# A change to a kernel

A Trainium2 kernel in raw Bass. Each change is traced through the code before it is run; then its result is given, and at the end why.

## The inputs

From the reference program:

~~~python
kernel_name = 'mk_adaln_d1_jaxref_r8_6d5e88'
~~~

The reference program's inputs, by name, type and shape:

~~~text
L0_attn_x: float32 [32, 256, 128]
L0_attn_Wq1: float32 [128, 128]
L0_attn_bq1: float32 [128]
L0_attn_Wk1: float32 [128, 128]
L0_attn_bk1: float32 [128]
L0_attn_Wk2: float32 [128, 128]
L0_attn_bk2: float32 [128]
L0_attn_Wproj: float32 [128, 128]
L0_attn_bproj: float32 [128]
L0_ffn_centroids: float32 [8, 128]
L0_ffn_ln_g: float32 [8, 128]
L0_ffn_ln_b: float32 [8, 128]
L0_ffn_W1: float32 [8, 128, 512]
L0_ffn_b1: float32 [8, 512]
L0_ffn_W2: float32 [8, 512, 128]
L0_ffn_b2: float32 [8, 128]
L0_c: float32 [32, 128]
L0_wmod: float32 [128, 768]
~~~

## The kernel

This version passes the check below. Parts that the changes do not touch are left out, as marked.

~~~python
from contextlib import ExitStack
import numpy as np
import concourse.bass as bass
from concourse import mybir
P = 128
F32 = mybir.dt.float32
BF16 = mybir.dt.bfloat16
I32 = mybir.dt.int32
ALU = mybir.AluOpType
ACT = mybir.ActivationFunctionType
AX = mybir.AxisListType
LN_EPS = 1e-5
CUM_EPS = 1e-6
MA_SLOPE = 0.02
MA_K = 0.02
LN_SCALE = 2.0 ** -44
LN_SHIFT = -44 * 0.6931471805599453
def build_block(nc, x, Wq1, bq1, Wk1, bk1, Wk2, bk2, Wproj, bproj, centroids, ln_g, ln_b,
                W1, b1, W2, b2, cond, wmod, out):
    B, L, D = x.shape
    E, _, F = W1.shape
    T = B * L
    NT = T // P
    CS = 2
    CT = CS * L
    CN = CT // P
    NC = T // CT
    GT = 2 * CN
    LP = L + 1
    FT = 2 * P
    FS = FT // P
    NJ = T // FT + E - 1
# ... lines 33 to 38 stand in the diff
    assert D == P and NC % 2 == 0 and B == 32
    xt = x.rearrange("b l d -> (b l) d").rearrange("(t p) d -> p t d", p=P)
    ot = out.rearrange("b l d -> (b l) d").rearrange("(t p) d -> p t d", p=P)
    W1f = W1.rearrange("e d f -> (e d) f")
    W2f = W2.rearrange("e f d -> (e f) d")
    rows_dram = nc.dram_tensor("expert_rows", ((E + 1) * RS, W), F32, kind="Internal").ap()
# ... lines 45 to 47 left out
    with ExitStack() as ctx:
        def sb(name, shape, dt=F32):
            return ctx.enter_context(nc.sbuf_tensor(name, shape, dt))
        def sem(name):
            return ctx.enter_context(nc.semaphore(name))
        ctx.enter_context(nc.allow_non_contiguous_dma(reason="biases are loaded as columns"))
        ctx.enter_context(nc.allow_low_precision(reason="numbers of slots are whole and below 2^24"))
        bank = [ctx.enter_context(nc.psum_tensor(f"bank{i}", [P, 512], F32)) for i in range(8)]
        ps_x, ps_q, ps_k, ps_k2, ps_proj, ps_z, ps_h, ps_gate = bank
        ident = sb("ident", [P, P])
# ... lines 58 to 68 left out
        neg_half = sb("neg_half", [P, CN])
# ... lines 70 to 72 left out
        wT = sb("wT", [P, 4, P])
        bias_raw = sb("bias_raw", [P, 3])
        bias = sb("bias", [P, 3])
        cent_raw = sb("cent_raw", [E, D])
        centT = sb("centT", [P, E])
        cond_sb = sb("cond_sb", [B, D])
# ... lines 79 to 81 left out
        wmod_sb = sb("wmod_sb", [P, 6 * D])
# ... lines 83 to 88 left out
        shared = sb("shared", [P, max(2 * B * D, NJ * FS * W)])
        wg = shared[:, 0:B * D].rearrange("p (b d) -> p b d", b=B)
        gbp_row = shared[0:1, B * D:2 * B * D].rearrange("p (b d) -> p b d", b=B)
# ... lines 92 to 97 stand in the diff
        x1_sb = sb("x1_sb", [P, 2, CN, D])
        work = sb("work", [P, 13 * 2 * CS * LP])
# ... lines 100 to 105 left out
        xh = sb("xh", [P, 2, CN, D])
        hT = carve([2, CS, LP])
        Kp = carve([2, CS, LP])
        KVp = carve([2, CS, LP])
        tq = carve([2, CS, LP])
        t2 = carve([2, CS, LP])
# ... lines 112 to 118 left out
        Mp = carve([2, CS, LP])
        Ot = sb("Ot", [P, 2, CS, L])
        zz = sb("zz", [P, 2, CN, D])
# ... lines 122 to 131 stand in the diff
        pick_c = sb("pick_c", [P, GT])
        onehot = sb("onehot", [P, GT, E], BF16)
# ... lines 134 to 137 left out
        slots = sb("slots", [P, GT], I32)
# ... lines 139 to 146 left out
        past = sb("past", [P, NJ, E])
        tile_e = sb("tile_e", [P, NJ])
        tile_ec = sb("tile_ec", [P, NJ])
# ... lines 150 to 156 stand in the diff
        mail = sb("mail", [1, 2, 2], I32)
        w1_sb = carve([2, F])
        w2_sb = carve([2, FC, D])
# ... lines 160 to 165 left out
        hid = carve([2, FC, FT])
        yT = carve([2, FT])
        u_sb = carve([2, FS, D])
# ... lines 169 to 175 stand in the diff
        s_const = sem("constants"); s_ident = sem("ident_ready"); s_iota = sem("iota_ready")
        s_pads = sem("pads_ready"); s_zero = sem("leading_columns")
# ... lines 178 to 186 stand in the diff
        s_SR = sem("SR_ready"); s_Oar = sem("Oar_ready"); s_E = sem("E_ready"); s_KE = sem("KE_ready")
        s_S2 = sem("S2_ready"); s_M = sem("M_ready"); s_O = sem("O_ready")
        s_proj = sem("proj_psum"); s_x1 = sem("x1_ready")
        s_zT = sem("zT_psum"); s_h2T = sem("h2T_ready"); s_h2 = sem("h2_psum"); s_row = sem("rows_ready")
        s_gates = sem("logits_psum"); s_oh = sem("onehot_steps"); s_ohr = sem("onehot_ready")
        s_rank = sem("rank_psum"); s_run = sem("run_steps"); s_slot = sem("slots_ready")
        s_scat = [sem(f"rows_scattered{i}") for i in range(2)]
        s_plan = sem("plan_steps"); s_planned = sem("plan_ready"); s_sel = sem("params_psum")
        s_par = sem("params_ready"); s_count = sem("counts_ready"); s_pad_out = sem("pads_out")
        s_mail = sem("mail_ready"); s_read = sem("mail_read")
        s_rin = [sem(f"rows_in{i}") for i in range(2)]
        s_win = [sem(f"expert_in{i}") for i in range(2)]
# ... lines 199 to 202 left out
        b_y = sem("b_y_psum"); b_yT = sem("b_yT_ready"); b_up = sem("b_u_psum"); b_u = sem("b_u_ready")
# ... lines 204 to 208 left out
        def alone(eng):
            eng.sem_inc(s_met[eng], 1)
        def wait(eng, s, value):
            if isinstance(value, int) and value <= 0:
                return
            eng.wait_ge(s, value)
        class At:
            def __init__(self, c, half, par):
                self.c, self.half, self.par = c, half, par
                self.fixed = isinstance(c, int)
            def __add__(self, o):
                k = self.par + o
                return At(self.c + o, self.half + k // 2, k % 2)
            def within(self, n):
                return not self.fixed or 0 <= self.c < n
        def walk(eng, first, lo, hi, last, body):
# ... lines 225 to 244 stand in the diff
            sp.dma_start(wg[:, :, :].rearrange("p b d -> p (b d)"),
                         gates_dram[0].rearrange("b d -> (b d)").partition_broadcast(P)).then_inc(s_gin, 16)
            sp.dma_start(gbp_row[:, :, :].rearrange("o b d -> o (b d)"),
                         gates_dram[2].rearrange("b d -> (b d)").partition_broadcast(1)).then_inc(s_gin, 16)
            x1t = x1_dram.rearrange("(t p) d -> p t d", p=P)
            def stream(c):
                m = c + 2
                if m.within(NC) and not (m.fixed and m.c < 2):
                    wait(sp, sA["norm"], CN * (m.c - 1))
                    alone(sp)
                    wait(sp, s_x[m.par], 16 * m.half)
                    alone(sp)
                    sp.dma_start(x_in[:, m.par, :, :], xt[:, bass.ds(m.c * CN, CN), :]).then_inc(s_x[m.par], 16)
                if c.within(NC):
                    wait(sp, s_x1, c.c - 1)
                    alone(sp)
                    wait(sp, s_xr[c.par], 16 * c.half)
                    alone(sp)
                    sp.dma_start(x_res[:, c.par, :, :], xt[:, bass.ds(c.c * CN, CN), :]).then_inc(s_xr[c.par], 16)
                o = c + (-1)
                if o.within(NC):
                    wait(sp, s_x1, o.c + 1)
                    alone(sp)
                    wait(sp, s_x1out[o.par], 16 * o.half)
                    alone(sp)
                    sp.dma_start(x1t[:, bass.ds(o.c * CN, CN), :], x1_sb[:, o.par, :, :]
                                 ).then_inc(s_x1out[o.par], 16)
            walk(sp, 0, 4, 14, NC + 1, stream)
            sp.dma_start(gb_bc[:, :, :].rearrange("p b d -> p (b d)"),
                         gates_dram[1].rearrange("b d -> (b d)").partition_broadcast(P)).then_inc(s_gbin, 16)
            sp.wait_ge(s_pads, 2)
            sp.dma_start(rows_dram[E * RS:E * RS + FT, :].rearrange("(s p) w -> p s w", p=P),
                         pad_rows[:, :, :]).then_inc(s_pad_out, 16)
            sp.wait_ge(s_count, 1)
            for e in range(E):
                end = sp.value_load(end_i[0:1, e:e + 1], min_val=e * RS, max_val=e * RS + T)
                sp.dma_start(rows_dram[bass.ds(end, FT), :].rearrange("(s p) w -> p s w", p=P),
                             pad_rows[:, :, :]).then_inc(s_pad_out, 16)
# ... lines 283 to 300 stand in the diff
            ut = u_dram.rearrange("(t p) d -> p t d", p=P)
# ... lines 302 to 307 left out
        def _(pool):
# ... lines 309 to 312 left out
            pool.memset(neg_half[:, :], -0.5).then_inc(s_const, 1)
            pool.memset(ones_row[:, :], 1.0).then_inc(s_const, 1)
            pool.memset(ones_bf[:, :], 1.0).then_inc(s_const, 1)
            pool.memset(lower[:, :], 1.0).then_inc(s_const, 1)
# ... lines 317 to 337 stand in the diff
                                 token_no[:, bass.ds(c * CN, CN)].unsqueeze(2)).then_inc(s_tok, 1)
                wait(pool, s_tok, c + 1)
# ... lines 340 to 380 stand in the diff
            pool.iota(part_i[:, :], pattern=[[0, 1]], base=0, channel_multiplier=1).then_inc(s_iota, 1)
            pool.memset(pad_rows[:, :, :], 0.0).then_inc(s_pads, 1)
            pool.wait_ge(s_pads, 1)
            pool.memset(pad_rows[:, :, D:W].bitcast(I32), T).then_inc(s_pads, 1)
# ... lines 385 to 387 left out
            pool.tensor_copy(tile_no[:, :], iota_j[:, :]).then_inc(s_iota, 1)
            pool.tensor_copy(part_no[:, :], part_i[:, :]).then_inc(s_iota, 1)
            pool.memset(run_mask[:, :].rearrange("p (e t) -> p e t", e=E)[:, :, 0:1], 0.0).then_inc(s_iota, 1)
            for e in range(E):
# ... lines 392 to 401 stand in the diff
                    alone(pool)
                    pool.tensor_copy(mail[0:1, m.par, :],
                                     plan[0:1, bass.ds(m.c, 1), :].rearrange("p o w -> p (o w)")
                                     ).then_inc(s_mail, 1)
# ... lines 406 to 430 left out
        def _(pe):
            pe.wait_ge(s_ident, 2)
            pe.wait_ge(s_w, 64)
# ... lines 434 to 439 stand in the diff
            pe.wait_ge(s_mod_in, 16)
            for n, part in enumerate((0, 1, 3, 4)):
                mm = pe.matmul(ps_k2[:, n * B:(n + 1) * B], wmod_sb[:, part * D:(part + 1) * D], condT[:, :],
                               start=True, stop=True)
            mm.then_inc(s_setup_pe, 1)
            for n, part in enumerate((2, 5)):
                mm = pe.matmul(ps_proj[0:B, n * D:(n + 1) * D], condT[:, :], wmod_sb[:, part * D:(part + 1) * D],
# ... lines 447 to 451 left out
            def ranks(g):
                wait(pe, s_ohr, g + 1)
                oh = onehot[:, :, :].rearrange("p t e -> p e t")
                pe.matmul(ps_gate[:, GT * E:2 * GT * E].rearrange("p (e t) -> p e t", e=E), lower[:, :], oh,
                          start=True, stop=True)
# ... lines 457 to 473 stand in the diff
                        s = t * P // L
                        seq = o.c * CS + s
                        dst = ps_proj[:, t * P:(t + 1) * P]
                        pe.matmul(dst, Ot[:, o.par, s, (t * P) % L:(t * P) % L + P],
                                  wg[:, bass.ds(seq, 1), :].rearrange("p o d -> p (o d)"), start=True, stop=False)
                        mm = pe.matmul(dst, ones_row[:, :],
# ... lines 480 to 494 stand in the diff
                    wait(pe, s_h2T, 2 * z.c)
# ... lines 496 to 510 stand in the diff
                        mm = pe.transpose(ps_h[:, t * P:(t + 1) * P], h2T[:, k, t * P:(t + 1) * P], ident[:, :])
                    mm.then_inc(s_h2, 1)
                    if k == 0:
                        wait(pe, s_slot, z.half)
                    for t in range(CN):
                        at = (k * CN + t) * E
                        mm = pe.matmul(ps_gate[:, at:at + E], h2T[:, k, t * P:(t + 1) * P], centT[:, :],
                                       start=True, stop=True)
# ... lines 519 to 525 stand in the diff
            mm.then_inc(s_sel, 1)
            for s in (s_x1, s_row, s_K, s_tq, s_t2):
                pe.wait_ge(s, NC)
            pe.wait_ge(s_h2T, 2 * NC)
            def expert_tile(j):
# ... lines 531 to 559 left out
                if j.within(NJ):
                    k = j.par
                    for f in range(FC):
# ... lines 563 to 566 left out
                        mm = pe.matmul((ps_q, ps_k)[k][:, 0:FT], w2_sb[:, k, f, :], hid[:, k, f, :],
                                       start=(f == 0), stop=(f == FC - 1))
                    mm.then_inc(b_y, 1)
# ... lines 570 to 592 stand in the diff
            act.wait_ge(s_setup_act, 6)
            def chunk(c):
                n = c + 1
                if n.within(NC):
                    if n.fixed and n.c == 0:
                        act.wait_ge(s_modw, 4)
                    wait(act, s_xT, n.c + 1)
                    wait(act, s_O, n.c - 1)
                    for s in range(CS):
# ... lines 602 to 617 stand in the diff
                    wait(act, s_gates, z.c - 1)
                    for s in range(CS):
# ... lines 620 to 637 stand in the diff
                                   ACT.Copy).then_inc(s_row, 1)
            walk(act, *A_SPAN, chunk)
            act.wait_ge(s_sel, 1)
            act.activation(par[:, :, :], ps_x[:, 0:NV * NJ].rearrange("p (v j) -> p v j", v=NV),
                           ACT.Copy).then_inc(s_par, 1)
# ... lines 643 to 659 stand in the diff
                    wait(act, b_y, j.c - 1)
                    for f in range(2):
                        a = act.activation(hid[:, k, f, :], ps_proj[:, f * FT:(f + 1) * FT], ACT.Relu,
                                           bias=column(3 + f, j.c))
# ... lines 664 to 682 left out
        def _(dve):
            dve.memset(seq_mask[:, :], 1.0).then_inc(s_zero, 1)
            for k, (buf, v) in enumerate(((Kp, CUM_EPS), (KVp, 0.0))):
                dve.memset(buf[:, :, :, 0:1], v).then_inc(s_zero, 1)
            dve.memset(Ep[:, :, :, 0:2], 0.0).then_inc(s_zero, 1)
            dve.memset(Mp[:, :, :, 1:2], 0.0).then_inc(s_zero, 1)
# ... lines 689 to 706 stand in the diff
                dve.tensor_reduce(top[:, :], lg, AX.X, ALU.max).then_inc(s_oh, 1)
# ... lines 708 to 720 left out
            def slots_of(g):
                n = GT * E
                wait(dve, s_rank, g + 1)
                dve.tensor_copy(run_in[:, :, 0:1], run_out[:, :, GT:GT + 1]).then_inc(s_run, 1)
                dve.tensor_copy(run_in[:, :, 1:GT + 1],
                                ps_gate[:, 2 * n:3 * n].rearrange("p (e t) -> p e t", e=E)).then_inc(s_run, 1)
                wait(dve, s_run, 5 * g + 2)
                dve.tensor_tensor_scan(run_out[:, :, :].rearrange("p e t -> p (e t)"), run_mask[:, :],
                                       run_in[:, :, :].rearrange("p e t -> p (e t)"), 0.0, ALU.mult,
                                       ALU.add).then_inc(s_run, 1)
                wait(dve, s_run, 5 * g + 3)
                dve.tensor_tensor(slot_f[:, :, :], ps_gate[:, n:2 * n].rearrange("p (e t) -> p e t", e=E),
                                  run_out[:, :, 0:GT], ALU.add).then_inc(s_run, 1)
                wait(dve, s_run, 5 * g + 4)
                dve.tensor_tensor(slot_m[:, :, :], slot_f[:, :, :], onehot[:, :, :].rearrange("p t e -> p e t"),
                                  ALU.mult).then_inc(s_run, 1)
                wait(dve, s_run, 5 * g + 5)
                for k in range(2):
                    wait(dve, s_scat[k], 16 * CN * g)
                dve.tensor_reduce(slots[:, :], slot_m[:, :, :].rearrange("p e t -> p t e"), AX.X,
                                  ALU.add).then_inc(s_slot, 1)
            def chunk(c):
                here = c.within(NC)
                k = c.par
                if here:
                    if c.fixed and c.c == 0:
                        dve.wait_ge(s_zero, 6)
                    wait(dve, s_K, c.c + 1)
# ... lines 749 to 764 stand in the diff
                    wait(dve, s_xr[o.par], 16 * (o.half + 1))
                    wait(dve, s_x1out[o.par], 16 * o.half)
# ... lines 767 to 788 stand in the diff
                    wait(dve, s_M, c.c + 1)
# ... lines 790 to 806 stand in the diff
                                  ALU.add).then_inc(s_modw, 1)
# ... lines 808 to 817 left out
            dve.wait_ge(s_gabs, 1)
# ... lines 819 to 832 stand in the diff
                step[0] += 1
                ins.then_inc(s_plan, 1)
                dve.wait_ge(s_plan, step[0])
# ... lines 836 to 852 left out
            then(dve.tensor_tensor(is_e[:, :, :], is_e[:, :, :],
                                   shift[:, :].unsqueeze(1).to_broadcast([P, NJ, E + 1]), ALU.mult))
# ... lines 855 to 862 stand in the diff
                    k = j.par
                    wait(dve, b_l1[1], j.c + 1)
                    wait(dve, b_y, j.c - 1)
# ... lines 866 to 934 left out
~~~

## The check

Each version is built for the chip and then run in the instruction-level simulator with its race detector on. The run must end, and the outputs must be finite and agree with the reference within bounds. A version can fail by a data race, a semaphore race, a deadlock, NaN or inf, wrong values, a read of memory that it has not written, or a refusal by the build. The simulator fills memory that was never written with NaN and refuses most reads of bytes that still belong to an earlier tile. The race detector takes semaphore waits and drains, with what follows from them, as order. Queue order serves between TensorE's matmuls and transposes, except in the row-tile case below; on another engine it does not order a compute instruction's write after an earlier compute instruction's read, whatever the distance. It also counts as data races, when nothing orders them, two engines on one PSUM bank and 32-partition quadrant, reads included; two matmuls from different row tiles of one tiling mode into one bank and quadrant; and two Pool instructions in which different Q7 cores both read or both write the same 16 partitions, the cores being counted from each operand's start partition. A wait on an engine's compute instruction covers its earlier compute instructions. Most reads of SBUF or PSUM bytes last written under another tensor's name are refused, padding included.

## Change 1, to the kernel above

~~~diff
--- before.py
+++ after.py
@@ -33,6 +33,7 @@
     FC = F // P
     RS = T + FT
     W = D + 1
+    AHEAD = 3
     NV = 3 + FC
     ISQ = float(D) ** -0.5
     KAPPA = MA_SLOPE * ISQ
@@ -92,6 +93,7 @@
         rows_all = shared[:, 0:NJ * FS * W].rearrange("p (j s w) -> p j s w", j=NJ, s=FS)
         gb_bc = sb("gb_bc", [P, B, D])
         lnbias = sb("lnbias", [P, 1])
+        epsv = sb("epsv", [P, 1])
         params = sb("params", [E, NV * D])
         x_in = sb("x_in", [P, 2, CN, D])
         x_res = sb("x_res", [P, 2, CN, D])
@@ -122,10 +124,10 @@
         h2T = sb("h2T", [P, 2, CT])
         rows = sb("rows", [P, 2, CN, W])
         bn = [sb(f"bn{i}", [P, 2, CN, 6]) for i in range(2)]
-        mv = [sb(f"mv{i}", [P, 2, CN, 2]) for i in range(2)]
-        veps = [sb(f"veps{i}", [P, 2, CN]) for i in range(2)]
-        rstd = [sb(f"rstd{i}", [P, 2, CN]) for i in range(2)]
-        negm = [sb(f"negm{i}", [P, 2, CN]) for i in range(2)]
+        mv = sb("mv", [P, 2, 2, CN, 2])
+        lnv = sb("lnv", [P, 2, 2, CN])
+        rstd = sb("rstd", [P, 2, 2, CN])
+        negm = sb("negm", [P, 2, CN])
         top = sb("top", [P, GT])
         is_top = sb("is_top", [P, GT, E])
         pick = sb("pick", [P, GT])
@@ -150,7 +152,7 @@
         is_e = sb("is_e", [P, NJ, E + 1])
         row_f = sb("row_f", [P, NJ])
         row_g = sb("row_g", [P, NJ])
-        plan = sb("plan", [P, NJ, 2], I32)
+        plan = sb("plan", [P, NJ + AHEAD, 2], I32)
         sel = sb("sel", [E, NJ])
         par = sb("par", [P, NV, NJ])
         used[0] = 0
@@ -169,7 +171,7 @@
         ids = sb("ids", [P, 2, FS], I32)
         uc = carve([4, GT, D])
         x1c = sb("x1c", [P, 4, GT, D])
-        s_w = sem("weights_in"); s_small = sem("small_in"); s_mod_in = sem("mod_in")
+        s_w = sem("weights_in"); s_small = sem("small_in"); s_cond = sem("cond_in"); s_mod_in = sem("mod_in")
         s_x = [sem(f"x_in{i}") for i in range(2)]
         s_xr = [sem(f"x_res{i}") for i in range(2)]
         s_x1out = [sem(f"x1_out{i}") for i in range(2)]
@@ -178,9 +180,9 @@
         s_setup_pe = sem("setup_pe"); s_setup_act = sem("setup_act"); s_modw = sem("mod_ready"); s_lnb = sem("ln_shift_ready")
         s_th = sem("cond_tanh"); s_silu = sem("cond_silu"); s_gate = sem("gate_steps"); s_gabs = sem("gate_abs"); s_ise = sem("is_expert"); s_tok = sem("token_numbers")
         s_gout = sem("gates_out"); s_gin = sem("gates_in"); s_gbin = sem("gb_in"); s_wg = sem("wg_ready")
-        names = ("bn aggr veps rstd negm norm").split()
-        sA = {n: sem("x_" + n) for n in names}
-        sB = {n: sem("z_" + n) for n in names}
+        sA = {n: sem("x_" + n) for n in ("bn", "aggr", "norm")}
+        sB = {n: sem("z_" + n) for n in ("bn", "aggr", "norm")}
+        s_lnv = sem("ln_var_ready"); s_rstd = sem("rstd_ready"); s_negm = sem("neg_mean_ready")
         s_xT = sem("xT_psum"); s_hT = sem("hT_ready"); s_qkv = sem("qkv_psum")
         s_tq = sem("tq_ready"); s_t2 = sem("t2_ready"); s_K = sem("K_ready"); s_KV = sem("KV_ready")
         s_Kc = sem("Kc_ready"); s_Sc = sem("Sc_ready"); s_ln = sem("lnK_ready"); s_R = sem("R_ready")
@@ -225,20 +227,21 @@
             for c in range(first, lo):
                 body(At(c, c // 2, c % 2))
             with eng.Fori(lo // 2, hi // 2) as i:
-                body(At(i * 2, i, 0))
-                body(At(i * 2 + 1, i, 1))
+                at = At(i * 2 + lo % 2, i, lo % 2)
+                body(at)
+                body(at + 1)
             for c in range(hi, last):
                 body(At(c, c // 2, c % 2))
-        A_SPAN = (-2, 6, 14, NC + 4)
-        B_SPAN = (-3, 4, 36, NJ + 2)
+        A_SPAN = (-3, 7, 13, NC + 5)
+        B_SPAN = (-4, 4, 36, NJ + 1)
         s_met = {eng: sem(f"met_{n}") for n, eng in (("pool", nc.gpsimd), ("dve", nc.vector), ("sp", nc.sync))}
         block = ctx.enter_context(nc.Block())
         @block.sync
         def _(sp):
+            for k in range(2):
+                sp.dma_start(x_in[:, k, :, :], xt[:, k * CN:(k + 1) * CN, :]).then_inc(s_x[k], 16)
             for n, w in enumerate((Wq1, Wk1, Wk2, Wproj)):
                 sp.dma_start(w_raw[:, n, :], w).then_inc(s_w, 16)
-            for k in range(2):
-                sp.dma_start(x_in[:, k, :, :], xt[:, k * CN:(k + 1) * CN, :]).then_inc(s_x[k], 16)
             sp.wait_ge(s_gate, 6)
             sp.dma_start(gates_dram.rearrange("g b d -> b g d"), gates[:, :, :]).then_inc(s_gout, 16)
             sp.wait_ge(s_gout, 16)
@@ -283,18 +286,27 @@
             sp.wait_ge(s_pad_out, 16 * (E + 1))
             for k in range(2):
                 sp.wait_ge(s_scat[k], 16 * NT // 2)
-            def load_tile(j):
-                sp.wait_ge(s_mail, j.c + 1)
+            def load_tile(m):
+                sp.wait_ge(s_mail, m.c + 1)
                 alone(sp)
-                r = sp.value_load(mail[0:1, j.par, 1:2], min_val=0, max_val=E * RS)
+                e = sp.value_load(mail[0:1, m.par, 0:1], min_val=0, max_val=E - 1)
+                r = sp.value_load(mail[0:1, m.par, 1:2], min_val=0, max_val=E * RS)
                 sp.sem_inc(s_read, 1)
-                alone(sp)
-                wait(sp, s_rin[j.par], 16 * j.half)
-                alone(sp)
-                sp.dma_start(rows_all[:, bass.ds(j.c, 1), :, :].rearrange("p j s w -> p (j s) w"),
-                             rows_dram[bass.ds(r, FT), :].rearrange("(s p) w -> p s w", p=P)
-                             ).then_inc(s_rin[j.par], 16)
-            walk(sp, 0, 2, 38, NJ, load_tile)
+                if m.within(NJ):
+                    wait(sp, s_rin[m.par], 16 * m.half)
+                    alone(sp)
+                    sp.dma_start(rows_all[:, bass.ds(m.c, 1), :, :].rearrange("p j s w -> p (j s) w"),
+                                 rows_dram[bass.ds(r, FT), :].rearrange("(s p) w -> p s w", p=P)
+                                 ).then_inc(s_rin[m.par], 16)
+                j = m + (-AHEAD)
+                if j.within(NJ):
+                    wait(sp, b_y, j.c - 1)
+                    alone(sp)
+                    sp.dma_start(w1_sb[:, j.par, :], W1f[bass.ds(e * D, D), :]).then_inc(s_win[j.par], 16)
+                    sp.dma_start(w2_sb[:, j.par, :, :],
+                                 W2f[bass.ds(e * F, F), :].rearrange("(k p) d -> p k d", p=P)
+                                 ).then_inc(s_win[j.par], 16)
+            walk(sp, 0, 6, 38, NJ + AHEAD, load_tile)
             for k in range(2):
                 sp.wait_ge(s_uout[k], 16 * FS * ((NJ + 1 - k) // 2))
                 sp.wait_ge(s_x1out[k], 16 * NC // 2)
@@ -317,21 +329,7 @@
             pool.wait_ge(s_const, 4)
             pool.affine_select(out=lower[:, :], in_=lower[:, :], compare_op=ALU.is_gt, fill=0.0,
                                base=0, pattern=[[1, P]], channel_multiplier=-1).then_inc(s_const, 1)
-            def rsqrt_steps(at, s, mv_t, veps_t, rstd_t, negm_t, src, dst):
-                k = at.par
-                wait(pool, s["aggr"], CN * (at.c + 1))
-                alone(pool)
-                pool.tensor_scalar(veps_t[:, k, :], mv_t[:, k, :, 1], LN_EPS, None, ALU.add).then_inc(s["veps"], 1)
-                pool.tensor_scalar(negm_t[:, k, :], mv_t[:, k, :, 0], -1.0, None, ALU.mult).then_inc(s["negm"], 1)
-                wait(pool, s["veps"], at.c + 1)
-                pool.tensor_tensor(rstd_t[:, k, :], veps_t[:, k, :], neg_half[:, :], ALU.pow).then_inc(s["rstd"], 1)
-                wait(pool, s["negm"], at.c + 1)
-                wait(pool, s["rstd"], at.c + 1)
-                alone(pool)
-                for t in range(CN):
-                    pool.tensor_scalar(dst[:, k, t, :], src(t), negm_t[:, k, t:t + 1], rstd_t[:, k, t:t + 1],
-                                       ALU.add, ALU.mult).then_inc(s["norm"], 1)
-            def scatter(c, g, first):
+            def number_rows(c, g, first):
                 wait(pool, s_scat[first], 16 * CN * g)
                 alone(pool)
                 pool.tensor_copy(rows[:, first, :, D:W].bitcast(I32),
@@ -340,41 +338,49 @@
                 wait(pool, s_row, c + 1)
                 wait(pool, s_slot, g + 1)
                 alone(pool)
-                for t in range(CN):
+            def send(c, tiles):
+                for t in tiles:
                     pool.indirect_dma_start(rows_dram, bass.IndirectOffsetOnAxis(
-                        ap=slots[:, first * CN + t:first * CN + t + 1], axis=0),
-                        rows[:, first, t, :], None).then_inc(s_scat[first], 16)
-            def front_and_back(c):
+                        ap=slots[:, c.par * CN + t:c.par * CN + t + 1], axis=0),
+                        rows[:, c.par, t, :], None).then_inc(s_scat[c.par], 16)
+            def chunk(c):
+                s = c + (-5)
+                if s.within(NC):
+                    if s.fixed and s.c == 0:
+                        pool.wait_ge(s_iota, 1)
+                    number_rows(s.c, s.half, s.par)
+                    send(s, range(CN - 1))
                 if c.within(NC):
                     k = c.par
                     wait(pool, s_R, c.c + 1)
                     wait(pool, s_Sc, c.c + 1)
                     pool.tensor_tensor(SRp[:, k, :, 1:LP], Sc[:, k, :, 1:LP], lnK[:, k, :, 1:LP],
                                        ALU.mult).then_inc(s_SR, 1)
-                s = c + (-4)
-                if s.within(NC):
-                    if s.fixed and s.c == 0:
-                        pool.wait_ge(s_iota, 1)
-                    scatter(s.c, s.half, s.par)
-                z = c + (-1)
-                if z.within(NC):
-                    wait(pool, s_zT, z.c - 1)
-                    rsqrt_steps(z, sB, mv[1], veps[1], rstd[1], negm[1],
-                                lambda t: x1_sb[:, z.par, t, :], zz)
                 a = c + 2
                 if a.within(NC):
+                    k = a.par
+                    wait(pool, sA["aggr"], CN * (a.c + 1))
+                    alone(pool)
+                    pool.tensor_scalar(negm[:, k, :], mv[:, k, 0, :, 0], -1.0, 0.0, ALU.mult,
+                                       ALU.add).then_inc(s_negm, 1)
                     wait(pool, s_xT, a.c - 1)
-                    rsqrt_steps(a, sA, mv[0], veps[0], rstd[0], negm[0],
-                                lambda t: x_in[:, a.par, t, :], xh)
+                    wait(pool, s_rstd, a.c + 1)
+                    wait(pool, s_negm, a.c + 1)
+                    alone(pool)
+                    for t in range(CN):
+                        pool.tensor_scalar(xh[:, k, t, :], x_in[:, k, t, :], negm[:, k, t:t + 1],
+                                           rstd[:, k, 0, t:t + 1], ALU.add, ALU.mult).then_inc(sA["norm"], 1)
                 n = c + 1
                 if n.within(NC):
                     k = n.par
                     wait(pool, s_hT, 2 * (n.c + 1))
                     wait(pool, s_K, n.c + 1)
-                    wait(pool, s_zero, 6)
+                    if n.fixed and n.c == 0:
+                        pool.wait_ge(s_zero, 6)
                     pool.tensor_tensor(KVp[:, k, :, 1:LP], Kp[:, k, :, 1:LP], hT[:, k, :, 1:LP],
                                        ALU.mult).then_inc(s_KV, 1)
-            front_and_back(At(-2, -1, 0))
+                if s.within(NC):
+                    send(s, range(CN - 1, CN))
             pool.iota(token_no[:, :], pattern=[[P, NT]], base=0, channel_multiplier=1).then_inc(s_iota, 1)
             pool.iota(iota_i[:, :, :], pattern=[[0, GT], [1, E]], base=-E, channel_multiplier=0).then_inc(s_iota, 1)
             pool.iota(iota_j[:, :], pattern=[[1, NJ]], base=0, channel_multiplier=0).then_inc(s_iota, 1)
@@ -392,10 +398,10 @@
                 pool.memset(run_out[:, e, GT:GT + 1], float(e * RS)).then_inc(s_iota, 1)
             for e in range(E + 1):
                 pool.memset(region[:, e:e + 1], float(e * RS)).then_inc(s_iota, 1)
-            walk(pool, *(-1,) + A_SPAN[1:], front_and_back)
+            walk(pool, *A_SPAN, chunk)
             def expert_step(j):
-                m = j + 3
-                if m.within(NJ):
+                m = j + 4
+                if m.within(NJ + AHEAD):
                     if m.fixed and m.c == 0:
                         pool.wait_ge(s_planned, 2)
                     wait(pool, s_read, m.c - 1)
@@ -434,6 +440,7 @@
             for n in range(4):
                 pe.transpose(ps_q[:, n * P:(n + 1) * P], w_raw[:, n, :], ident[:, :]).then_inc(s_setup_pe, 1)
             pe.wait_ge(s_silu, 1)
+            pe.wait_ge(s_small, 16 * 9)
             pe.transpose(ps_k[:, 0:B], cond_silu[:, :], ident[0:B, 0:B])
             pe.transpose(ps_k[:, B:B + E], cent_raw[:, :], ident[0:E, 0:E]).then_inc(s_setup_pe, 1)
             pe.wait_ge(s_setup_act, 2)
@@ -457,17 +464,22 @@
                 pe.matmul(ps_gate[:, 2 * GT * E:3 * GT * E].rearrange("p (e t) -> p e t", e=E), ones_bf[:, :], oh,
                           start=True, stop=True).then_inc(s_rank, 1)
             def chunk(c):
-                if c.par == 0:
-                    g = c + (-4)
-                    if g.within(NC):
-                        if g.fixed and g.c == 0:
-                            pe.wait_ge(s_const, 5)
-                        ranks(g.half)
+                g = c + (-5)
+                if g.par == 0 and g.within(NC):
+                    if g.fixed and g.c == 0:
+                        pe.wait_ge(s_const, 5)
+                    ranks(g.half)
+                n = c + 1
+                if n.within(NC):
+                    wait(pe, sA["norm"], CN * (n.c + 1))
+                    wait(pe, s_hT, 2 * n.c)
+                    for t in range(CN):
+                        mm = pe.transpose(ps_x[:, t * P:(t + 1) * P], xh[:, n.par, t, :], ident[:, :])
+                    mm.then_inc(s_xT, 1)
                 o = c + (-1)
                 if o.within(NC):
                     if o.fixed and o.c == 0:
                         pe.wait_ge(s_wg, 1)
-                        pe.wait_ge(s_gin, 32)
                     wait(pe, s_O, o.c + 1)
                     wait(pe, s_x1, o.c)
                     for t in range(CN):
@@ -480,15 +492,13 @@
                                        gbp_row[:, bass.ds(seq, 1), :].rearrange("p o d -> p (o d)"),
                                        start=False, stop=True)
                     mm.then_inc(s_proj, 1)
-                n = c + 1
                 if n.within(NC):
-                    k = n.par
-                    wait(pe, sA["norm"], CN * (n.c + 1))
-                    wait(pe, s_hT, 2 * n.c)
-                    for t in range(CN):
-                        mm = pe.transpose(ps_x[:, t * P:(t + 1) * P], xh[:, k, t, :], ident[:, :])
-                    mm.then_inc(s_xT, 1)
-                z = c + (-2)
+                    wait(pe, s_hT, 2 * (n.c + 1))
+                    for m, (dst, free) in enumerate(((ps_k, s_K), (ps_q, s_tq), (ps_k2, s_t2))):
+                        wait(pe, free, n.c)
+                        pe.matmul(dst[:, :], wT[:, (1, 0, 2)[m], :], hT[:, n.par, :, 1:LP],
+                                  start=True, stop=True).then_inc(s_qkv, 1)
+                z = c + (-3)
                 if z.within(NC):
                     k = z.par
                     wait(pe, sB["norm"], CN * (z.c + 1))
@@ -496,15 +506,6 @@
                     for t in range(CN):
                         mm = pe.transpose(ps_z[:, t * P:(t + 1) * P], zz[:, k, t, :], ident[:, :])
                     mm.then_inc(s_zT, 1)
-                if n.within(NC):
-                    k = n.par
-                    wait(pe, s_hT, 2 * (n.c + 1))
-                    for m, (dst, free) in enumerate(((ps_q, s_tq), (ps_k2, s_t2), (ps_k, s_K))):
-                        wait(pe, free, n.c)
-                        pe.matmul(dst[:, :], wT[:, (0, 2, 1)[m], :], hT[:, k, :, 1:LP],
-                                  start=True, stop=True).then_inc(s_qkv, 1)
-                if z.within(NC):
-                    k = z.par
                     wait(pe, s_h2T, 2 * (z.c + 1))
                     wait(pe, s_row, z.c)
                     for t in range(CN):
@@ -519,7 +520,7 @@
                     mm.then_inc(s_gates, 1)
             walk(pe, *A_SPAN, chunk)
             pe.wait_ge(s_planned, 1)
-            pe.wait_ge(s_small, 16 * 10)
+            pe.wait_ge(s_small, 16 * 9)
             for n in range(NV):
                 mm = pe.matmul(ps_x[:, n * NJ:(n + 1) * NJ], params[:, n * D:(n + 1) * D], sel[:, :],
                                start=True, stop=True)
@@ -570,23 +571,24 @@
             walk(pe, *B_SPAN, expert_tile)
         @block.scalar
         def _(act):
-            act.dma_start(cond_sb[:, :], cond).then_inc(s_small, 16)
+            act.dma_start(cond_sb[:, :], cond).then_inc(s_cond, 16)
+            act.dma_start(wmod_sb[:, :], wmod).then_inc(s_mod_in, 16)
             act.dma_start(cent_raw[:, :], centroids).then_inc(s_small, 16)
             for n, v in enumerate((bq1, bk2, bk1)):
                 act.dma_start(bias_raw[:, n:n + 1], v.rearrange("(p o) -> p o", o=1)).then_inc(s_small, 16)
-            act.dma_start(wmod_sb[:, :], wmod).then_inc(s_mod_in, 16)
             act.dma_start(bproj_bc[:, :], bproj.partition_broadcast(B)).then_inc(s_small, 16)
             act.dma_start(params[:, 0:D], ln_g).then_inc(s_small, 16)
             act.dma_start(params[:, D:2 * D], ln_b).then_inc(s_small, 16)
             act.dma_start(params[:, 2 * D:3 * D], b2).then_inc(s_small, 16)
             act.dma_start(params[:, 3 * D:NV * D], b1).then_inc(s_small, 16)
-            act.wait_ge(s_small, 16 * 10)
+            act.wait_ge(s_cond, 16)
             act.activation(cond_th[:, :], cond_sb[:, :], ACT.Tanh, scale=0.5).then_inc(s_th, 1)
             act.wait_ge(s_setup_pe, 4)
             act.activation(wT[:, :, :], ps_q[:, :].rearrange("p (n d) -> p n d", n=4), ACT.Copy).then_inc(s_setup_act, 1)
             act.wait_ge(s_setup_pe, 5)
             act.activation(condT[:, :], ps_k[:, 0:B], ACT.Copy, scale=0.5).then_inc(s_setup_act, 1)
             act.activation(centT[:, :], ps_k[:, B:B + E], ACT.Copy).then_inc(s_setup_act, 1)
+            act.wait_ge(s_small, 16 * 9)
             act.mul(bias[:, 0:1], bias_raw[:, 0:1], 0.5).then_inc(s_setup_act, 1)
             act.mul(bias[:, 1:2], bias_raw[:, 1:2], 0.5 * MA_K * ISQ).then_inc(s_setup_act, 1)
             act.copy(bias[:, 2:3], bias_raw[:, 2:3]).then_inc(s_setup_act, 1)
@@ -602,16 +604,42 @@
                         act.activation(hT[:, n.par, s, 1:LP], ps_x[:, s * L:(s + 1) * L], ACT.Identity,
                                        bias=mod[:, 0, bass.ds(n.c * CS + s, 1)],
                                        scale=mod[:, 1, bass.ds(n.c * CS + s, 1)]).then_inc(s_hT, 1)
+                k = c.par
+                a, y = c + 2, c + (-2)
+                kinds = slice(0 if a.within(NC) else 1, 2 if y.within(NC) else 1)
                 if c.within(NC):
-                    k = c.par
-                    if c.fixed and c.c == 0:
-                        act.wait_ge(s_lnb, 1)
                     wait(act, s_Kc, c.c + 1)
                     act.activation(lnK[:, k, :, :], Kc[:, k, :, :], ACT.Ln, scale=LN_SCALE).then_inc(s_ln, 1)
+                if a.within(NC) or y.within(NC):
+                    if c.fixed and c.c == -2:
+                        act.wait_ge(s_lnb, 2)
+                    if a.within(NC):
+                        wait(act, sA["aggr"], CN * (a.c + 1))
+                    if y.within(NC):
+                        wait(act, sB["aggr"], CN * (y.c + 1))
+                        wait(act, sB["norm"], CN * (y.c - 1))
+                    if a.within(NC):
+                        wait(act, sA["norm"], CN * (a.c - 1))
+                    act.activation(lnv[:, k, kinds, :], mv[:, k, kinds, :, 1], ACT.Ln, bias=epsv[:, :]
+                                   ).then_inc(s_lnv, 1)
+                if c.within(NC):
                     wait(act, s_ln, c.c + 1)
                     act.activation(lnK[:, k, :, :], lnK[:, k, :, :], ACT.Exp, scale=-1.0,
                                    bias=lnbias[:, :]).then_inc(s_R, 1)
-                z = c + (-2)
+                if a.within(NC) or y.within(NC):
+                    wait(act, s_lnv, c.c + 3)
+                    act.activation(rstd[:, k, kinds, :], lnv[:, k, kinds, :], ACT.Exp, scale=-0.5
+                                   ).then_inc(s_rstd, 1)
+                if n.within(NC):
+                    for m, (src, dst, f, b, scale, done) in enumerate((
+                            (ps_k, Kp, ACT.Exp, 2, 1.0, s_K), (ps_q, tq, ACT.Tanh, 0, 0.5, s_tq),
+                            (ps_k2, t2, ACT.Tanh, 1, 0.5 * MA_K * ISQ, s_t2))):
+                        wait(act, s_qkv, 3 * n.c + m + 1)
+                        if n.fixed and n.c == 0 and m == 0:
+                            act.wait_ge(s_zero, 6)
+                        act.activation(dst[:, n.par, :, 1:LP], src[:, :].rearrange("p (s l) -> p s l", s=CS), f,
+                                       bias=bias[:, b:b + 1], scale=scale).then_inc(done, 1)
+                z = c + (-3)
                 if z.within(NC):
                     k = z.par
                     wait(act, s_zT, z.c + 1)
@@ -620,18 +648,6 @@
                         act.activation(h2T[:, k, s * L:(s + 1) * L], ps_z[:, s * L:(s + 1) * L], ACT.Identity,
                                        bias=mod[:, 2, bass.ds(z.c * CS + s, 1)],
                                        scale=mod[:, 3, bass.ds(z.c * CS + s, 1)]).then_inc(s_h2T, 1)
-                if n.within(NC):
-                    k = n.par
-                    for m, (src, dst, f, scale, done) in enumerate((
-                            (ps_q, tq, ACT.Tanh, 0.5, s_tq), (ps_k2, t2, ACT.Tanh, 0.5 * MA_K * ISQ, s_t2),
-                            (ps_k, Kp, ACT.Exp, 1.0, s_K))):
-                        wait(act, s_qkv, 3 * n.c + m + 1)
-                        if n.fixed and n.c == 0 and m == 2:
-                            act.wait_ge(s_zero, 6)
-                        act.activation(dst[:, k, :, 1:LP], src[:, :].rearrange("p (s l) -> p s l", s=CS), f,
-                                       bias=bias[:, m:m + 1], scale=scale).then_inc(done, 1)
-                if z.within(NC):
-                    k = z.par
                     wait(act, s_h2, z.c + 1)
                     wait(act, s_scat[k], 16 * CN * z.half)
                     act.activation(rows[:, k, :, 0:D], ps_h[:, :].rearrange("p (t d) -> p t d", t=CN),
@@ -643,17 +659,7 @@
             act.wait_ge(s_par, 1)
             def column(v, j):
                 return par[:, v, bass.ds(j, 1)]
-            act.wait_ge(s_planned, 2)
             def expert_tile(j):
-                n = j + 1
-                if n.within(NJ):
-                    e = act.value_load(plan[0:1, bass.ds(n.c, 1), 0:1].rearrange("p o w -> p (o w)"),
-                                       min_val=0, max_val=E - 1)
-                    wait(act, b_y, n.c - 1)
-                    act.dma_start(w1_sb[:, n.par, :], W1f[bass.ds(e * D, D), :]).then_inc(s_win[n.par], 16)
-                    act.dma_start(w2_sb[:, n.par, :, :],
-                                  W2f[bass.ds(e * F, F), :].rearrange("(k p) d -> p k d", p=P)
-                                  ).then_inc(s_win[n.par], 16)
                 if j.within(NJ):
                     k = j.par
                     wait(act, b_l1[0], j.c + 1)
@@ -689,18 +695,18 @@
             dve.wait_ge(s_zero, 1)
             dve.memset(seq_mask[:, :].rearrange("p (s l) -> p s l", s=CS)[:, :, 0:1], 0.0).then_inc(s_zero, 1)
             dve.memset(lnbias[:, :], LN_SHIFT).then_inc(s_lnb, 1)
-            def stats(at, s, src, bn_t, mv_t):
+            dve.memset(epsv[:, :], LN_EPS).then_inc(s_lnb, 1)
+            def stats(at, s, src, kind):
+                k = at.par
+                for t in range(CN):
+                    dve.bn_stats(bn[kind][:, k, t, :], src[:, k, t, :]).then_inc(s["bn"], 1)
+            def means(at, s, kind):
                 k = at.par
                 wait(dve, s["norm"], CN * (at.c - 1))
-                for t in range(CN):
-                    dve.bn_stats(bn_t[:, k, t, :], src[:, k, t, :]).then_inc(s["bn"], 1)
                 wait(dve, s["bn"], CN * (at.c + 1))
                 alone(dve)
                 for t in range(CN):
-                    dve.bn_aggr(mv_t[:, k, t, :], bn_t[:, k, t, :]).then_inc(s["aggr"], 1)
-            def first_stats(a):
-                wait(dve, s_x[a.par], 16 * (a.half + 1))
-                stats(a, sA, x_in, bn[0], mv[0])
+                    dve.bn_aggr(mv[:, k, kind, t, :], bn[kind][:, k, t, :]).then_inc(s["aggr"], 1)
             def group_of(g):
                 wait(dve, s_gates, 2 * (g + 1))
                 lg = ps_gate[:, 0:GT * E].rearrange("p (t e) -> p t e", e=E)
@@ -749,16 +755,18 @@
                     dve.tensor_tensor_scan(Kc[:, k, :, :].rearrange("p s l -> p (s l)"), seq_mask[:, :],
                                            Kp[:, k, :, :].rearrange("p s l -> p (s l)"), 0.0,
                                            ALU.mult, ALU.add).then_inc(s_Kc, 1)
+                s = c + (-5)
+                if s.par == 0 and s.within(NC):
+                    slots_of(s.half)
+                if here:
                     wait(dve, s_KV, c.c + 1)
                     dve.tensor_tensor_scan(Sc[:, k, :, :].rearrange("p s l -> p (s l)"), seq_mask[:, :],
                                            KVp[:, k, :, :].rearrange("p s l -> p (s l)"), 0.0,
                                            ALU.mult, ALU.add).then_inc(s_Sc, 1)
-                s = c + (-4)
-                if s.par == 0 and s.within(NC):
-                    slots_of(s.half)
-                a = c + 2
+                a = c + 3
                 if a.within(NC):
-                    first_stats(a)
+                    wait(dve, s_x[a.par], 16 * (a.half + 1))
+                    stats(a, sA, x_in, 0)
                 o = c + (-1)
                 if o.within(NC):
                     wait(dve, s_proj, o.c + 1)
@@ -767,22 +775,44 @@
                     wait(dve, sB["norm"], CN * (o.c - 1))
                     dve.tensor_tensor(x1_sb[:, o.par, :, :], ps_proj[:, :].rearrange("p (t d) -> p t d", t=CN),
                                       x_res[:, o.par, :, :], ALU.add).then_inc(s_x1, 1)
+                if a.within(NC):
+                    means(a, sA, 0)
+                if o.within(NC):
                     wait(dve, s_x1, o.c + 1)
-                    stats(o, sB, x1_sb, bn[1], mv[1])
+                    stats(o, sB, x1_sb, 1)
+                    means(o, sB, 1)
+                y = c + (-2)
+                def normalise(t):
+                    if y.within(NC):
+                        if t == 0:
+                            wait(dve, sB["aggr"], CN * (y.c + 1))
+                            wait(dve, s_rstd, y.c + 5)
+                            wait(dve, s_zT, y.c - 1)
+                        dve.tensor_scalar(zz[:, y.par, t, :], x1_sb[:, y.par, t, :], mv[:, y.par, 1, t, 0:1],
+                                          rstd[:, y.par, 1, t:t + 1], ALU.subtract, ALU.mult
+                                          ).then_inc(sB["norm"], 1)
                 if here:
                     wait(dve, s_SR, c.c + 1)
                     dve.scalar_tensor_tensor(out=Oar[:, k, :, 1:LP], in0=tq[:, k, :, 1:LP], scalar=1.0,
                                              in1=SRp[:, k, :, 1:LP], op0=ALU.add, op1=ALU.mult).then_inc(s_Oar, 1)
+                normalise(0)
+                if here:
                     wait(dve, s_Oar, c.c + 1)
                     dve.scalar_tensor_tensor(out=Ep[:, k, :, 2:LP], in0=Oar[:, k, :, 1:L], scalar=-0.5,
                                              in1=hT[:, k, :, 2:LP], op0=ALU.mult, op1=ALU.add).then_inc(s_E, 1)
+                normalise(1)
+                if here:
                     wait(dve, s_E, c.c + 1)
                     dve.scalar_tensor_tensor(out=Ep[:, k, :, 2:LP], in0=t2[:, k, :, 1:L], scalar=1.0,
                                              in1=Ep[:, k, :, 2:LP], op0=ALU.add, op1=ALU.mult).then_inc(s_KE, 1)
+                normalise(2)
+                if here:
                     wait(dve, s_KE, c.c + 1)
                     dve.tensor_tensor_scan(S2[:, k, :, :].rearrange("p s l -> p (s l)"), seq_mask[:, :],
                                            Ep[:, k, :, :].rearrange("p s l -> p (s l)"), 0.0,
                                            ALU.mult, ALU.add).then_inc(s_S2, 1)
+                normalise(3)
+                if here:
                     wait(dve, s_S2, c.c + 1)
                     dve.scalar_tensor_tensor(out=Mp[:, k, :, 2:LP], in0=tq[:, k, :, 1:L], scalar=1.0,
                                              in1=S2[:, k, :, 2:LP], op0=ALU.add, op1=ALU.mult).then_inc(s_M, 1)
@@ -790,17 +820,21 @@
                     wait(dve, s_proj, c.c - 1)
                     dve.scalar_tensor_tensor(out=Ot[:, k, :, :], in0=Mp[:, k, :, 1:LP], scalar=0.5 * KAPPA,
                                              in1=Oar[:, k, :, 1:LP], op0=ALU.mult, op1=ALU.add).then_inc(s_O, 1)
-                r = c + (-2)
+                    if c.fixed and c.c == 0:
+                        dve.wait_ge(s_gin, 32)
+                        dve.wait_ge(s_setup_act, 1)
+                        dve.tensor_tensor(wg[:, :, :], wg[:, :, :], wT[:, 3:4, :].to_broadcast([P, B, D]),
+                                          ALU.mult).then_inc(s_wg, 1)
+                r = c + (-3)
                 if r.par == 1 and r.within(NC):
                     if r.fixed and r.c == 1:
                         dve.wait_ge(s_iota, 9 + 2 * E + 1)
                     group_of(r.half)
-            dve.wait_ge(s_small, 16 * 10)
+            chunk(At(-3, -2, 1))
+            chunk(At(-2, -1, 0))
             dve.wait_ge(s_th, 1)
             dve.scalar_tensor_tensor(out=cond_silu[:, :], in0=cond_th[:, :], scalar=1.0, in1=cond_sb[:, :],
                                      op0=ALU.add, op1=ALU.mult).then_inc(s_silu, 1)
-            first_stats(At(0, 0, 0))
-            first_stats(At(1, 0, 1))
             dve.wait_ge(s_setup_pe, 6)
             for n in range(4):
                 dve.tensor_scalar(mod[:, n, :], ps_k2[:, n * B:(n + 1) * B], float(n % 2), None,
@@ -819,14 +853,11 @@
             dve.scalar_tensor_tensor(out=gates[:, 0:2, :], in0=gate_sign[:, :, :], scalar=-1.0,
                                      in1=gate_abs[:, :, :], op0=ALU.add, op1=ALU.mult).then_inc(s_gate, 1)
             dve.wait_ge(s_gate, 4)
+            dve.wait_ge(s_small, 16 * 9)
             dve.tensor_tensor(gates[:, 2, :], gates[:, 0, :], bproj_bc[:, :], ALU.mult).then_inc(s_gate, 1)
             dve.wait_ge(s_gate, 5)
             dve.tensor_scalar(gates[:, 0, :], gates[:, 0, :], 0.5, None, ALU.mult).then_inc(s_gate, 1)
-            dve.wait_ge(s_gin, 32)
-            dve.wait_ge(s_setup_act, 1)
-            dve.tensor_tensor(wg[:, :, :], wg[:, :, :], wT[:, 3:4, :].to_broadcast([P, B, D]),
-                              ALU.mult).then_inc(s_wg, 1)
-            walk(dve, *(0,) + A_SPAN[1:], chunk)
+            walk(dve, -1, *A_SPAN[1:], chunk)
             dve.wait_ge(s_slot, NT // GT)
             step = [0]
             def then(ins):
@@ -855,8 +886,9 @@
             then(dve.tensor_reduce(row_f[:, :], is_e[:, :, :], AX.X, ALU.add))
             then(dve.scalar_tensor_tensor(out=row_g[:, :], in0=tile_no[:, :], scalar=float(FT), in1=row_f[:, :],
                                           op0=ALU.mult, op1=ALU.add))
-            then(dve.tensor_copy(plan[:, :, 0], tile_ec[:, :]))
-            dve.tensor_scalar(plan[:, :, 1], row_g[:, :], float(E * RS), None, ALU.min).then_inc(s_planned, 1)
+            then(dve.memset(plan[:, :, :], 0.0))
+            then(dve.tensor_copy(plan[:, AHEAD:, 0], tile_ec[:, :]))
+            dve.tensor_scalar(plan[:, 0:NJ, 1], row_g[:, :], float(E * RS), None, ALU.min).then_inc(s_planned, 1)
             dve.wait_ge(s_par, 1)
             def expert_tile(j):
                 if j.within(NJ):
~~~

### Trace

1. The diff, hunk by hunk.
- AHEAD = 3; new `epsv`.
- `mv`, `lnv` and `rstd` become joint tensors [P, 2, 2, CN]-like; `negm` stays for kind 0 only; `plan` grows by AHEAD rows.
- New semaphores `s_cond`, `s_lnv`, `s_rstd`, `s_negm`; `sA`/`sB` keep bn, aggr, norm.
- `walk` accepts an odd `lo`; A_SPAN is (-3, 7, 13, NC+5), B_SPAN is (-4, 4, 36, NJ+1). SP issues x loads first.
- `load_tile` on SP now also loads expert weights, AHEAD steps late.
- Pool: the rsqrt steps go, sends are split, and only the first normalisation stays there.
- PE: reordered; ranks at c-5, z at c-3.
- ACT: Ln/Exp give rstd, K comes first, and the weight loads leave.
- DVE: `stats`/`means` are split, first statistics move from c+2 to c+3, the second normalisation moves here, and the wg scaling moves into chunk 0.
- `plan` is zeroed, then filled with an offset.

2. Sizes. B = 32 and CS = 2 give NC = 16. `normalise(0..3)` fits CN = 4, so CT = 512 and L = 256.

3. Does `walk` keep parity with lo = 7? `At(i * 2 + lo % 2, i, lo % 2)` with i = 3 gives c = 7, half 3, par 1; `at + 1` gives c = 8, half 4, par 0. i = 5 gives 11 and 12, and the tail starts at 13. The first trip, -3, has half -2 and par 1. In the loop a = c+3 reaches 15 and s = c-5 starts at 2, so all unfixed indices are in range. Indexing holds.

4. Are the rstd counts right? ACT raises `s_lnv` and `s_rstd` once per c from -2 (a = 0) to 17 (y = 15), so after trip c the count is c+3. ACT waits for `s_lnv` at c.c + 3. Pool waits for a.c + 1 = c+3. DVE waits for y.c + 5 = c+3. All three agree. `kinds` is slice(0,1) for c = -2..1, (0,2) up to 13, then (1,2), so no unwritten `mv` element is read.

5. Is overwriting `lnv` and `rstd` ordered after their reads? At c = 4, ACT waits `sA["norm"]` for 4*(6-1) = 20, so Pool has finished chunk 4, whose own wait on `s_rstd` covers the Exp that read `lnv` at c = 2. It also waits `sB["norm"]` for 4*(2-1) = 4, covering chunk 0. From c = 14 the second wait alone covers the slot. Those orders close.

6. `bn_stats` now runs before the norm wait in `means`. Is its write ordered after the `bn_aggr` of two chunks earlier? At c = 0, a = 3 overwrites chunk 1's slot. DVE has first waited `s_KV` for 1, and Pool's KVp at its trip -1 follows the wait for chunk 1's aggr (8). At c = -1, a = 2 overwrites chunk 0's slot. PE's wait on `s_silu` covers chunk 0's aggr, and DVE then waits `s_setup_pe` for 6, which PE raises after that. Ordered.

7. Setup counts. `s_small` now gets centroids 1, biases 3, bproj 1, params 4, so nine increments of 16, and all waits say 16 * 9. `cond_sb` reaches DVE through `s_th`, behind ACT's wait on `s_cond`. `epsv` is written on DVE with `s_lnb` 2 awaited by ACT at c = -2. These agree.

8. Does the deeper statistics lookahead still receive its input? DVE now does, in trip c:
`a = c + 3`, `wait(dve, s_x[a.par], 16 * (a.half + 1))`, `stats(a, sA, x_in, 0)`;
only afterwards comes `o = c + (-1)`, with `wait(dve, s_proj, o.c + 1)` and the add that raises `s_x1`.

The loads come from SP. Two are issued at the start (chunks 0 and 1); the others come from `stream`, which no hunk touches: `m = c + 2`, then x_res, then `o = c + (-1)` with `wait(sp, s_x1, o.c + 1)`. Nothing printed elsewhere increments `s_x`.

By hand:
- DVE trips -3 and -2: a = 0, 1, both preloaded.
- DVE trip -1: a = 2, needing `s_x[0]` >= 32. SP stream(0) loads m = 2 after `sA["norm"]` >= 4; Pool trip -2 does that. Fine.
- DVE trip 0: a = 3, needing `s_x[1]` >= 32. SP stream(0) has o = -1, outside, so it moves on. stream(1) waits `sA["norm"]` >= 8 from Pool trip -1 and loads m = 3. Fine.
- SP stream(1) continues: x_res for chunk 1 (`s_x1` >= 0 is skipped), then o = 0 is within, so `wait(sp, s_x1, 1)`.
- DVE trip 1: a = 4, par 0, half 2, so `s_x[0]` >= 48. Only chunks 0 and 2 have raised it, so it stands at 32. Chunk 4 is m = 4, issued by stream(2), behind SP's wait for `s_x1` >= 1.
- `s_x1` first rises for o = 0, in DVE trip 1, after the wait for 48.

9. Can anything break that circle? `s_x1` is raised only by DVE's add, which sits behind the blocked wait on the same in-order DVE program. SP's wait sits in its own program before stream(2). Before the change a was c+2: trip 1 asked for chunk 3, which stream(1) loads before waiting on x1, so no circle existed. With c+3 both engines wait on each other: DVE for chunk 4's input, SP for chunk 0's residual. It depends on no timing.

10. Remaining places, briefly. Pool's late last send waits for K and hT of c+1, which ACT gives before its `s_scat` wait, so that closes. Moving the wg scaling to DVE trip 0 keeps PE behind `s_wg`, whose DVE wait on `s_gin` 32 also covers `gbp_row`. In part B, m = j+4 from -4 starts at 0 and ends within NJ + AHEAD. `tensor_scalar` with two [P, 1] fp32 scalars in SBUF is a legal form.

11. Weighing. Semaphore counts and buffer reuse close in the places traced, and no race is found before trip 1. The fault of steps 8 and 9 is met on every schedule: DVE stops at `s_x[0]` >= 48 and SP at `s_x1` >= 1, after which the other engines run dry. The forecast is a hang.

Verdict before the run: it deadlocks (chance of passing: 3 in 100).

### Result

The version deadlocked.

~~~text
DeadlockException: Deadlock detected!
simulate(): machine quiescent with 13 timeline(s) still parked — deadlock:
  Core 0: DVE waits for SP, SP waits for DVE.
  The program has branches, so an instruction said to be still to come may never run.
  Core 0: DVE is stuck at I-3281 (BNStats, kernel.py:702): x_in0 (Sem104) is 32 and must be >= 48. SP I-87 (DMACopy, kernel.py:260) would add 16, but comes 5 instructions after I-80, where SP is stuck; 1 more instruction would add to it.
  Core 0: SP is stuck at I-80 (EventSemaphore, just before kernel.py:273): x1_ready (Sem157) is 0 and must be >= 1. DVE I-3287 (TensorTensor, kernel.py:776) would add 1, but comes 5 instructions after I-3281, where DVE is stuck; 11 more ins
~~~

## Trying a fix

Steps 8 and 9 found it: DVE's `x_in0` 32 against 48 is chunk 4's missing load, SP's `x1_ready` 0 against 1 is chunk 0's store wait. Storing x1 one trip later frees the load and keeps `a = c + 3`; the walk then needs one more trip.

~~~diff
--- before.py
+++ after.py
@@ -265,5 +265,5 @@
                     alone(sp)
                     sp.dma_start(x_res[:, c.par, :, :], xt[:, bass.ds(c.c * CN, CN), :]).then_inc(s_xr[c.par], 16)
-                o = c + (-1)
+                o = c + (-2)
                 if o.within(NC):
                     wait(sp, s_x1, o.c + 1)
@@ -273,5 +273,5 @@
                     sp.dma_start(x1t[:, bass.ds(o.c * CN, CN), :], x1_sb[:, o.par, :, :]
                                  ).then_inc(s_x1out[o.par], 16)
-            walk(sp, 0, 4, 14, NC + 1, stream)
+            walk(sp, 0, 4, 14, NC + 2, stream)
             sp.dma_start(gb_bc[:, :, :].rearrange("p b d -> p (b d)"),
                          gates_dram[1].rearrange("b d -> (b d)").partition_broadcast(P)).then_inc(s_gbin, 16)
~~~

Loading chunk c+3 in `stream(c + 1)` now needs only `s_x1` >= c-1, raised in DVE trip c-1. The store of chunk c-3, which DVE trip c awaits, belongs to `stream(c - 1)`, so no circle returns. The last trip, 17, stores chunk 15, and the loop's indices stay in range. The counts per slot are unchanged. Later trips and part B have not yet run with this change, so a hidden race there is the main risk. Chance of passing: 84 in 100.

The patched version passed the check.

The pass confirms that the circle is gone and later trips and part B run in the simulator; the patched version was not run on a chip. The patch cures the fault and keeps `a = c + 3`. Each x1 store moves one SP trip later. The forecast's "needs only `s_x1` >= c-1" is false: the load also waits for `wait(sp, sA["norm"], CN * (m.c - 1))` and its slot's `s_x`.

## Why change 1 failed

The rule comes from the code: a wait in one engine's in-order program stops everything after it, so a load must not stand behind a wait whose increment follows the use of that load. Before the change, DVE trip c asked for chunk c+2, which `stream(c)` issues ahead of that trip's wait for `s_x1` before the store; that order protected these lines.

A chip would hang too: the Trainium skill on hangs lists unsatisfiable semaphore waits as a cause.

The trace in hindsight. The forecast was right. Step 8 decided it, and step 9 showed that the circle depends on no timing. Step 9's "SP for chunk 0's residual" is imprecise: SP waits for chunk 0's finished x1 sum, since its `x_res` load was issued in stream(0). The first result settles nothing about the parts of steps 5 and 10 past the hang; the patched version's pass shows that they hold in the simulator. The trace named no second fault, and none appeared.

To carry over. When a consumer's lookahead is deepened, recheck the loader's lookahead: find the trip that issues each load and see whether a wait ahead of it needs something the consumer does only after that load arrives.
